# A change to a kernel

A Trainium2 kernel in raw Bass for eight cores. Each change is traced through the code before it is run; then its result is given, and at the end why.

## The inputs

From the reference program:

~~~python
kernel_name = 'mk_conv_preact_d4_conv_nchw1024_r4_341577'
~~~

The reference program's inputs, by name, type and shape, before any split over the cores:

~~~text
x: float32 [16, 256, 32, 32]
L0_conv_W: float32 [8, 32, 288]
L0_conv_b: float32 [8, 32]
L1_conv_weight: float32 [256, 256]
L1_conv_bias: float32 [256, 1]
L2_conv_w_qkv: float32 [768, 256]
L2_conv_w_lin: float32 [256, 256, 1, 1]
L2_conv_b_lin: float32 [256]
L3_conv_w_qkv: float32 [768, 256]
L3_conv_w_lin: float32 [256, 256, 1, 1]
L3_conv_b_lin: float32 [256]
~~~

## The kernel

This version passes the check below. Parts that the changes do not touch are left out, as marked.

~~~python
from collections import namedtuple
from contextlib import ExitStack
import concourse.bass as bass
import numpy as np
from concourse import mybir
F32 = mybir.dt.float32
ALU = mybir.AluOpType
ACT = mybir.ActivationFunctionType
AX = mybir.AxisListType
CORES = 8
P = 128
ALL_B, C, HH, WW = 16, 256, 32, 32
B = ALL_B // CORES
N = HH * WW
CH = C // P
GN_EPS = 1e-5
CG = 32
GH = P // CG
K = 3
TAPS = K * K
PADW = WW + K - 1
ROWS = 16
PART = ROWS + K - 1
PIECES = CH * 2
HEADS, D = 16, 16
I = D // 2
TOK4 = N // C
SCALE = D ** -0.5
BANK = 512
U = C // P
Q, KEY = 0, 1
SQ = 32
TB = P // SQ
S = SQ // TB
TL = 2
TH = SQ // TL
A, Bs = 0, 1
EVENTS = [("conv0", 0), ("conv0", 1), ("conv1", 0), ("conv1", 1), (A, 0), (A, 1)]
EV = {e: i for i, e in enumerate(EVENTS)}
Tile = namedtuple("Tile", "layer batch j t")
TILES = [Tile(layer, b, j, (layer * B + b) * TOK4 + j) for layer in (A, Bs) for b in range(B) for j in range(TOK4)]
LAST = len(TILES) - 1
ZEROS = 6
def tile(t):
# ... lines 45 to 57 stand in the diff
            return ctx.enter_context(nc.sbuf_tensor(name, shape, F32))
# ... lines 59 to 65 stand in the diff
        w0_sb = sb("w0_sb", [P, PIECES, TAPS + 1, CG])
        ones = sb("ones", [P, BANK])
        w1_sb = sb("w1_sb", [P, CH, C])
        wq_sb = sb("wq_sb", [P, 2, CH, 3 * C])
# ... lines 70 to 93 stand in the diff
        RA, RB, E = ([[sb(f"{n}{w}{i}", [P, U, C]) for i in range(2)] for w in (Q, KEY)] for n in ("RA", "RB", "E"))
        peak, total, rtotal = (sb(n, [P, 2, 2, U, HEADS]) for n in ("peak", "total", "rtotal"))
        KZ = [sb(f"KZ{i}", [P, D, U + 1, HEADS]) for i in range(2)]
        QZ = [sb(f"QZ{i}", [P, HEADS, U + 1, D]) for i in range(2)]
        KT = [sb(f"KT{i}", [P, TH, U * D, TL]) for i in range(2)]
        QT = [sb(f"QT{i}", [P, TH, U * HEADS, TL]) for i in range(2)]
        VT = [sb(f"VT{i}", [P, TH, D, TL]) for i in range(2)]
        o_sb = [sb(f"o_sb{i}", [P, D, U, HEADS]) for i in range(2)]
        lin_sb = [sb(f"lin_sb{i}", [P, CH, C]) for i in range(2)]
        V4 = sb("V4", [P, TB, TH, D, TL])
# ... lines 104 to 129 stand in the diff
        vt_done, v4_done = sem("vt_done"), sem("v4_done")
        add_done = (sem("addq_done"), sem("addk_done"))
        peak_done = (sem("peakq_done"), sem("peakk_done"))
        sub_done = (sem("subq_done"), sem("subk_done"))
        exp_done = (sem("expq_done"), sem("expk_done"))
        sum_done = (sem("sumq_done"), sem("sumk_done"))
        rsum_done = (sem("rsumq_done"), sem("rsumk_done"))
        div_done = (sem("divq_done"), sem("divk_done"))
        kt_done, qt_done = sem("kt_done"), sem("qt_done")
        ctx_sum, ctx_done, o_sum, o_done = sem("ctx_sum"), sem("ctx_done"), sem("o_sum"), sem("o_done")
# ... lines 140 to 147 stand in the diff
                for m in range(CH):
                    sp.dma_start(X[:, b, m, :], x[b, m * P:(m + 1) * P, :]).then_inc(x_loaded[b][m], 16)
            def load_pieces(b):
# ... lines 151 to 157 stand in the diff
            sp.dma_start(w1_sb[:], w1).then_inc(w1_loaded, 16)
            sp.dma_start(b1_sb[:], b1).then_inc(w1_loaded, 16)
            load_x(1)
            sp.dma_start(wq_sb[:, A], wq[:, A]).then_inc(attn_loaded[A], 16)
            sp.dma_start(rope_sb[:], rope).then_inc(attn_loaded[A], 16)
            sp.dma_start(wl_sb[:, A], wl[:, A]).then_inc(attn_loaded[A], 16)
            sp.dma_start(bl_sb[:], bl).then_inc(attn_loaded[A], 16)
            sp.dma_start(wq_sb[:, Bs], wq[:, Bs]).then_inc(attn_loaded[Bs], 16)
            sp.dma_start(wl_sb[:, Bs], wl[:, Bs]).then_inc(attn_loaded[Bs], 16)
            for t in TILES[:LAST]:
                if t.layer == Bs:
                    sp.wait_ge(out_done, t.t + 1)
                    sp.dma_start(y[t.batch, :, t.j * C:(t.j + 1) * C].rearrange("(m p) n -> p m n", p=P),
                                 lin_sb[t.t % 2][:]).then_inc(stored[t.t % 2], 16)
            t = TILES[LAST]
            for m in range(CH):
                sp.wait_ge(last_out, m + 1)
                sp.dma_start(y[t.batch, m * P:(m + 1) * P, t.j * C:(t.j + 1) * C], lin_sb[LAST % 2][:, m, :]
                             ).then_inc(stored[LAST % 2], 16)
            for i in range(2):
# ... lines 178 to 203 stand in the diff
                        for g in range(GH):
# ... lines 205 to 259 stand in the diff
            def q(t):
                pe.wait_ge(xn_dve, t.t // TOK4 + 1)
                bank_free(t, rot_done[Q])
                for u in range(U):
                    for k in range(CH):
                        last = pe.matmul(q_bank[t.t][:, u * C:(u + 1) * C],
                                         XQ[t.batch][:, k, t.j * C + u * P:t.j * C + (u + 1) * P],
                                         wq_sb[:, t.layer, k, 0:C], start=k == 0, stop=k == CH - 1)
                last.then_inc(q_done, 1)
            def kv(t):
                pe.wait_ge(xn_act, t.t // TOK4 + 1)
                bank_free(t, rot_done[KEY], vt_done)
                for u in range(U):
                    for k in range(CH):
                        last = pe.matmul(kv_pair[t.t][:, u * BANK:(u + 1) * BANK],
                                         XN[t.batch][:, k, t.j * C + u * P:t.j * C + (u + 1) * P],
                                         wq_sb[:, t.layer, k, C:3 * C], start=k == 0, stop=k == CH - 1)
                last.then_inc(kv_done, 1)
            def context(t):
# ... lines 279 to 282 left out
                for s in range(S):
                    for cg in range(TB):
                        tok = s * TB + cg
                        out = CT[cg * SQ:(cg + 1) * SQ, s * TB * D:(s + 1) * TB * D].rearrange("p (b e) -> p b e", b=TB)
                        last = pe.matmul(out, KT[t.t % 2][:, tok // TL, :, tok % TL], V4[:, :, tok // TL, :, tok % TL],
                                         start=True, stop=True, tile_position=(0, cg * SQ))
                last.then_inc(ctx_sum, 1)
            def attend(t):
# ... lines 291 to 297 left out
                for s in range(S):
                    for tb in range(TB):
                        tok = tb * S + s
                        out = OT[tb * SQ:(tb + 1) * SQ, s * TB * D:(s + 1) * TB * D].rearrange("p (b e) -> p b e", b=TB)
                        last = pe.matmul(out, QT[t.t % 2][:, tok // TL, :, tok % TL], C4[:, :, tok // TL, :, tok % TL],
                                         start=True, stop=True, tile_position=(0, tb * SQ))
                last.then_inc(o_sum, 1)
            def linear(t):
                if t.t:
                    pe.wait_ge(w_done, t.t)
                pe.wait_ge(o_done, t.t + 1)
                for m in range(CH):
                    for u in range(U):
                        last = pe.matmul(W[:, m * C:(m + 1) * C], wl_sb[:, t.layer, u, m * P:(m + 1) * P],
                                         o_sb[t.t % 2][:, :, u, :], start=u == 0, stop=u == U - 1)
                last.then_inc(lin_done, 1)
            pe.wait_ge(attn_loaded[A], 16 * 4)
# ... lines 315 to 356 stand in the diff
        @block.scalar
        def _(act):
            def normalize_pieces(b):
                act.wait_ge(x_norm_ready, b + 1)
# ... lines 361 to 368 stand in the diff
                act.wait_ge(norm_ready, EV["conv0", b] + 1)
                for m in range(CH):
                    normalize(EV["conv0", b], b, XN[b][:, m, :], X[:, b, m, :], m).then_inc(xn1_done, 1)
            for b in range(B):
                normalize_pieces(b)
            for b in range(B):
                pointwise_input(b)
            def attention_input(layer, b):
                if layer == A:
                    act.wait_ge(l1_done, b * 4 + 4)
                    e = EV["conv1", b]
                else:
                    act.wait_ge(kv_done, (b + 1) * TOK4)
                    e = EV[A, b]
                act.wait_ge(norm_ready, e + 1)
                for m in range(CH):
                    last = normalize(e, b, XN[b][:, m, :].rearrange("p (j c) -> p j c", j=TOK4),
                                     X[:, b, m, :].rearrange("p (c j) -> p j c", j=TOK4), m)
                last.then_inc(xn_act, 1)
# ... lines 388 to 390 left out
            def spread_v(t, squares):
# ... lines 392 to 395 left out
                for tb in squares:
                    rows = slice(tb * SQ, (tb + 1) * SQ)
                    last = act.activation(V4[rows, tb], VT[t.t % 2][rows], ACT.Copy)
                if squares[-1] == TB - 1:
                    last.then_inc(v4_done, 1)
            def spread_context(t):
# ... lines 402 to 404 left out
                for cg in range(TB):
                    rows = slice(cg * SQ, (cg + 1) * SQ)
                    last = act.activation(C4[rows, cg].rearrange("p a e b -> p a b e"),
                                          CT[rows, :].rearrange("p (s b e) -> p b s e", s=S, b=TB),
                                          ACT.Copy, scale=SCALE)
                last.then_inc(ctx_done, 1)
            def leave_linear(t):
                if t.t >= 2:
                    act.wait_ge(out_done, t.t - 1)
                if t.t >= B * TOK4 + 2:
                    act.wait_ge(stored[t.t % 2], 16 * ((t.t - B * TOK4) // 2))
                act.wait_ge(lin_done, t.t + 1)
                for m in range(CH):
                    last = act.activation(lin_sb[t.t % 2][:, m, :], W[:, m * C:(m + 1) * C], ACT.Identity,
                                          bias=bl_sb[:, t.layer, m:m + 1])
                last.then_inc(w_done, 1)
# ... lines 421 to 427 left out
            act.wait_ge(zeros_done, ZEROS)
            act.wait_ge(attn_loaded[A], 16 * 4)
            soften(TILES[0])
            exp(TILES[1], KEY)
            for t in TILES:
                n1, p, new = tile(t.t + 1), tile(t.t - 1), input_at(t)
                spread_context(t)
                if new and new[0] == Bs:
                    attention_input(*new)
                if n1:
                    soften(n1)
                if new and new[0] == A:
                    attention_input(*new)
                if p:
# ... lines 442 to 516 stand in the diff
                dve.tensor_tensor(X[:, b, m, :], X[:, b, m, :], TS[:, m, :], ALU.add).then_inc(res_done, 1)
            def conv0_stats(b, m):
                if b or m:
                    dve.wait_ge(res_pool, b * CH + m)
                else:
# ... lines 522 to 544 stand in the diff
            conv0_stats(0, 0)
            conv0_stats(0, 1)
            gn(EV["conv0", 0])
            for m in range(CH):
                trade(1, m)
            def attention_input(layer, b):
                if layer == Bs:
                    dve.wait_ge(q_done, (b + 1) * TOK4)
                e = EV["conv1" if layer == A else A, b]
                dve.wait_ge(norm_ready, e + 1)
                for m in range(CH):
                    for u in range(U):
                        last = dve.tensor_scalar(
# ... lines 558 to 560 left out
                last.then_inc(xn_dve, 1)
            def rotate(t, w):
# ... lines 563 to 574 left out
                dve.wait_ge(q_done if w == Q else kv_done, t.t + 1)
                dve.tensor_tensor(ra, src, cos, ALU.mult)
                dve.tensor_tensor(rb[x0], src[x1], sin[x0], ALU.mult)
                dve.tensor_tensor(rb[x1], src[x0], sin[x1], ALU.mult).then_inc(rot_done[w], 1)
            def softmax_axis(a, w):
                return a[:].rearrange("p u (m n) -> p u m n", n=D)
            def peaks(t, w):
                dve.wait_ge(add_done[w], t.t + 1)
                dve.tensor_reduce(peak[:, t.t % 2, w], softmax_axis(RA[w][t.t % 2], w), AX.X, ALU.max).then_inc(peak_done[w], 1)
            def sums(t, w):
                dve.wait_ge(exp_done[w], t.t + 1)
                dve.tensor_reduce(total[:, t.t % 2, w], softmax_axis(E[w][t.t % 2], w), AX.X, ALU.add).then_inc(sum_done[w], 1)
# ... lines 587 to 593 left out
            def transpose_k(t):
                if t.t >= 2:
                    dve.wait_ge(ctx_sum, t.t - 1)
                dve.wait_ge(div_done[KEY], t.t + 1)
                for u in range(U):
                    last = dve.transpose(KT[t.t % 2][:, :, u * D:(u + 1) * D, :].rearrange("p a d b -> p d a b"),
                                         KZ[t.t % 2][:, :, u:u + 2, :])
                last.then_inc(kt_done, 1)
            def transpose_q(t):
                if t.t >= 2:
                    dve.wait_ge(o_sum, t.t - 1)
                dve.wait_ge(div_done[Q], t.t + 1)
                for u in range(U):
                    last = dve.transpose(QT[t.t % 2][:, :, u * HEADS:(u + 1) * HEADS, :].rearrange("p a h b -> p h a b"),
                                         QZ[t.t % 2][:, :, u:u + 2, :])
                last.then_inc(qt_done, 1)
            def transpose_o(t):
                if t.t >= 2:
                    dve.wait_ge(lin_done, t.t - 1)
                dve.wait_ge(o_sum, t.t + 1)
                dve.transpose(o_sb[t.t % 2][:].rearrange("p e u h -> p e (u h)"),
                              OT.rearrange("p (t e) -> p e t", e=D)).then_inc(o_done, 1)
# ... lines 616 to 660 stand in the diff
                        rotate(n1, Q)
# ... lines 662 to 669 stand in the diff
                if t.t == 0:
                    rotate(third, KEY)
                if n1:
                    if t.t:
                        peaks(n1, Q)
                    sums(n1, KEY)
                if t.t == 0:
                    rotate(third, Q)
                    transpose_v(third)
                transpose_o(t)
                if n1:
# ... lines 681 to 690 stand in the diff
            for m in range(CH):
                dve.scalar_tensor_tensor(out=lin_sb[LAST % 2][:, m, :], in0=W[:, m * C:(m + 1) * C],
                                         scalar=bl_sb[:, t.layer, m:m + 1],
                                         in1=X[:, t.batch, m, t.j * C:(t.j + 1) * C],
                                         op0=ALU.add, op1=ALU.add).then_inc(last_out, 1)
        @block.gpsimd
# ... lines 697 to 715 stand in the diff
                pool.tensor_tensor(X[:, b, m, :], X[:, b, m, :], TS[:, m, :], ALU.add).then_inc(res_pool, 1)
            pool.wait_ge(half_done, 1)
            for b in range(B):
                x_gn(b)
            add_traded(0, 1)
            gn(EV["conv0", 0])
            for m in range(CH):
                add_traded(1, m)
            pool.wait_ge(zeros_done, ZEROS)
# ... lines 725 to 727 left out
            def rows(a):
# ... lines 729 to 731 left out
            def add(t, w):
                pool.wait_ge(rot_done[w], t.t + 1)
                ra = RA[w][t.t % 2][:]
                pool.tensor_tensor(ra, ra, RB[w][t.t % 2][:], ALU.add).then_inc(add_done[w], 1)
            def sub(t, w):
                pool.wait_ge(peak_done[w], t.t + 1)
                ra = rows(RA[w][t.t % 2][:])
                pool.tensor_tensor(ra, ra, spread(peak, t, w), ALU.subtract).then_inc(sub_done[w], 1)
            def divide(t, w):
                pool.wait_ge(rsum_done[w], t.t + 1)
                if t.t >= 2:
                    pool.wait_ge(qt_done if w == Q else kt_done, t.t - 1)
                i = t.t % 2
                out = (QZ if w == Q else KZ)[i][:, :, 0:U + 1:2, :].rearrange("p m u n -> p u m n")
                pool.tensor_tensor(out, rows(E[w][i][:]), spread(rtotal, t, w), ALU.mult).then_inc(div_done[w], 1)
            def residual(t):
                pool.wait_ge(w_done, t.t + 1)
                now = X[:, t.batch, :, t.j * C:(t.j + 1) * C]
                new = now if t.layer == A else lin_sb[t.t % 2][:]
                pool.tensor_tensor(new, lin_sb[t.t % 2][:], now, ALU.add).then_inc(out_done, 1)
            def each(stage, t):
                for w in (KEY, Q):
                    stage(t, w)
            first, second = TILES[0:2]
            for stage, t in ((add, first), (sub, first), (add, second)):
                each(stage, t)
            for w in (KEY, Q):
                divide(first, w)
# ... lines 760 to 776 stand in the diff
    import concourse.bacc as bacc
    from concourse.bass_utils import run_bass_kernel_spmd
    def halves(v):
        v = np.asarray(v)
        v = v.reshape(CH, P, -1).transpose(1, 0, 2)
        return np.ascontiguousarray(v[:, :, 0] if v.shape[2] == 1 else v)
    def qkv(w):
        q, k, v = np.asarray(w).reshape(HEADS, 3, D, C).transpose(1, 0, 2, 3)
        return halves(np.concatenate([a.reshape(C, C) for a in (q, k.transpose(1, 0, 2), v.transpose(1, 0, 2))]).T)
    def layers(of, *vs):
        return np.ascontiguousarray(np.stack([of(v) for v in vs], axis=1))
    tokens = np.arange(N, dtype=np.float32).reshape(U, P, TOK4).transpose(1, 2, 0)
    tokens = np.stack([tokens.reshape(SQ, TB, TOK4, U).transpose(1, 0, 2, 3).reshape(P, TOK4, U), tokens], axis=1)
    freq = (np.float32(1) / np.float32(10000) ** (np.arange(0, D, 2, dtype=np.float32) / np.float32(D))).astype(np.float32)
# ... lines 791 to 798 stand in the diff
    bias = np.zeros((CH, GH, CG, 1, CG), np.float32)
    bias[:, :, 0, 0, :] = np.asarray(L0_conv_b).reshape(CH, GH, CG)
    w0 = np.concatenate([w0, bias], axis=3)
    w0 = turned([w0[q // 2] for q in range(PIECES)])
    def pieces(image):
        image = np.pad(image, ((0, 0), (1, 1), (1, 1))).reshape(CH, GH, CG, PADW, PADW)
        rows = [image[q // 2, :, :, q % 2 * ROWS:q % 2 * ROWS + PART] for q in range(PIECES)]
        return turned(rows).reshape(P, PIECES, PART * PADW)
    shared = {
        "w0": np.ascontiguousarray(w0),
        "w1": halves(np.asarray(L1_conv_weight).T), "b1": halves(np.asarray(L1_conv_bias).reshape(C)),
# ... lines 810 to 816 stand in the diff
             "x": np.ascontiguousarray(images[core].reshape(B, C, N)), **shared} for core in range(CORES)]
    nc = bacc.Bacc("TRN2", target_bir_lowering=False, num_devices=1)
    args = [nc.dram_tensor(n, a.shape, mybir.dt.from_np(a.dtype), kind="ExternalInput").ap() for n, a in maps[0].items()]
    y = nc.dram_tensor("y", (B, C, N), F32, kind="ExternalOutput").ap()
    build(nc, *args, y)
    r = run_bass_kernel_spmd(nc, maps, core_ids=list(range(CORES)))
    return np.concatenate([r.results[core]["y"] for core in range(CORES)]).reshape(ALL_B, C, HH, WW)
~~~

## The check

Each version is built for the chip and then run in the instruction-level simulator with its race detector on. The run must end, and the outputs must be finite and agree with the reference within bounds. A version can fail by a data race, a semaphore race, a deadlock, NaN or inf, wrong values, a read of memory that it has not written, or a refusal by the build. The simulator fills memory that was never written with NaN and refuses most reads of bytes that still belong to an earlier tile. The race detector takes semaphore waits and drains, with what follows from them, as order. Queue order serves between TensorE's matmuls and transposes, except in the row-tile case below; on another engine it does not order a compute instruction's write after an earlier compute instruction's read, whatever the distance. It also counts as data races, when nothing orders them, two engines on one PSUM bank and 32-partition quadrant, reads included; two matmuls from different row tiles of one tiling mode into one bank and quadrant; and two Pool instructions in which different Q7 cores both read or both write the same 16 partitions, the cores being counted from each operand's start partition. A wait on an engine's compute instruction covers its earlier compute instructions. Most reads of SBUF or PSUM bytes last written under another tensor's name are refused, padding included.

## Change 1, to the kernel above

~~~diff
--- before.py
+++ after.py
@@ -45,13 +45,10 @@
     return TILES[t] if 0 <= t <= LAST else None
 def ends(t):
     return t and t.layer == A and t.j == TOK4 - 1
-def norm_at(t):
-    p3 = tile(t.t - 3)
-    return EV[A, p3.batch] if ends(p3) else None
 def input_at(t):
     p3 = tile(t.t - 3)
     return (A, 1) if t.t == 1 else (Bs, p3.batch) if ends(p3) else None
-def build(nc, xr, x, w0, w1, b1, wq, wl, bl, rope, group_in, y):
+def build(nc, xr, x, w0, w1, b1, wq, wl, bl, rope, y):
     ctx = ExitStack()
     with ctx:
         def sb(name, shape):
@@ -59,7 +56,6 @@
         def sem(name):
             return ctx.enter_context(nc.semaphore(name))
         X = sb("X", [P, B, CH, N])
-        group = sb("group", [P, 3, P])
         rope_sb = sb("rope_sb", [P, 2, TOK4, U, 2, D])
         b1_sb = sb("b1_sb", [P, CH])
         bl_sb = sb("bl_sb", [P, 2, CH])
@@ -70,24 +66,21 @@
         wl_sb = sb("wl_sb", [P, 2, CH, C])
         ne = len(EVENTS)
         bn6 = sb("bn6", [P, ne, CH, TOK4, 6])
-        mv = sb("mv", [P, ne, CH, 2])
-        gn_means = sb("gn_means", [P, ne, CH])
-        gn_d = sb("gn_d", [P, ne, CH])
-        gn_dd = sb("gn_dd", [P, ne, CH])
-        gn_dv = sb("gn_dv", [P, ne, CH])
-        gn_nm = sb("gn_nm", [P, ne, CH])
-        gn_ve = sb("gn_ve", [P, ne, CH])
-        mhalf = sb("mhalf", [P, CH])
-        norm = sb("norm", [P, ne, 2, CH])
+        stats = sb("stats", [P, ne, 2, SQ])
+        folded = sb("folded", [P, ne, 3, SQ])
+        group_mv = sb("group_mv", [P, ne, 2, TB])
+        group_ve = sb("group_ve", [P, ne, TB])
+        mhalf = sb("mhalf", [P, TB])
+        group_norm = sb("group_norm", [P, ne, 2, TB])
+        norm = sb("norm", [P, ne, 2, SQ])
         XR = [sb(f"XR{b}", [P, PIECES, PART, PADW]) for b in range(B)]
         x_bn6 = sb("x_bn6", [P, B, PIECES, 6])
-        x_mv = sb("x_mv", [P, B, PIECES, 2])
-        x_rhs = sb("x_rhs", [P, B, 2, 2, CH])
-        x_d = sb("x_d", [P, B, 2, CH])
-        x_dd = sb("x_dd", [P, B, 2, CH])
-        x_nm = sb("x_nm", [P, B, 2, CH])
-        x_ve = sb("x_ve", [P, B, 2, CH])
-        x_norm = sb("x_norm", [P, B, 2, 2, CH])
+        x_stats = sb("x_stats", [P, B, 2, 2, SQ])
+        x_folded = sb("x_folded", [P, B, 2, 3, SQ])
+        x_group_mv = sb("x_group_mv", [P, B, 2, TB])
+        x_group_ve = sb("x_group_ve", [P, B, TB])
+        x_group_norm = sb("x_group_norm", [P, B, 2, TB])
+        x_norm = sb("x_norm", [P, B, 2, 2, SQ])
         TS = sb("TS", [P, CH, N])
         XN = [sb(f"XN{b}", [P, CH, N]) for b in range(B)]
         XQ = [sb("XQ0", [P, CH, N])[:], TS[:]]
@@ -104,26 +97,27 @@
         C4 = sb("C4", [P, TB, TH, D, TL])
         pairs = [ctx.enter_context(nc.psum_tensor(f"pair{i}", [P, U * BANK], F32)) for i in range(4)]
         banks = [pair[:, c * BANK:(c + 1) * BANK] for pair in pairs for c in range(2)]
-        CV = pairs[0:CH]
-        QB, CT, OT, W, GN = banks[2:7]
-        kv_pair = [pairs[2 if t.t == 1 else 0] for t in TILES]
-        q_bank = [banks[7] if t.t == 1 else QB for t in TILES]
-        L1 = [OT, W, banks[7], CT]
+        CV = [pairs[b * CH:(b + 1) * CH] for b in range(B)]
+        L1 = [banks[b * 4:(b + 1) * 4] for b in range(B)]
+        QB, CT, OT, W = banks[2:6]
+        SPARE = banks[7]
+        kv_pair = [pairs[3 if t.t == 1 else 0] for t in TILES]
+        q_bank = [OT if t.t == 1 else QB for t in TILES]
         KV = [pair[:].rearrange("p (u w n) -> p u w n", u=U, w=2) for pair in kv_pair]
-        XGN = GN[:, 2 * ne * CH:2 * ne * CH + B * 2 * PIECES].rearrange("p (b k c m) -> p b k c m", b=B, k=2, c=2)
         xr_loaded = [[sem(f"xr_loaded{b}{q}") for q in range(PIECES)] for b in range(B)]
         x_loaded = [[sem(f"x_loaded{b}{m}") for m in range(CH)] for b in range(B)]
-        group_loaded, w0_loaded, w1_loaded = sem("group_loaded"), sem("w0_loaded"), sem("w1_loaded")
+        w0_loaded, w1_loaded = sem("w0_loaded"), sem("w1_loaded")
         attn_loaded = [sem(f"attn_loaded{layer}") for layer in (A, Bs)]
-        half_done, ones_done, zeros_done = sem("half_done"), sem("ones_done"), sem("zeros_done")
-        x_bn_done, x_aggr_done, x_gn_rhs, x_gn_sum = sem("x_bn_done"), sem("x_aggr_done"), sem("x_gn_rhs"), sem("x_gn_sum")
-        x_gn_diff, x_gn_sq, x_gn_var, x_gn_rstd = sem("x_gn_diff"), sem("x_gn_sq"), sem("x_gn_var"), sem("x_gn_rstd")
+        ones_done, half_done, counts_done, zeros_done = sem("ones_done"), sem("half_done"), sem("counts_done"), sem("zeros_done")
+        x_bn_done, x_aggr_done, x_fold_done, x_mv_done = sem("x_bn_done"), sem("x_aggr_done"), sem("x_fold_done"), sem("x_mv_done")
+        x_ve_done, x_rstd_done, x_shift_done = sem("x_ve_done"), sem("x_rstd_done"), sem("x_shift_done")
         x_norm_ready, x_normed_act, x_normed_dve = sem("x_norm_ready"), sem("x_normed_act"), sem("x_normed_dve")
         conv_done = sem("conv_done")
         ts_done = [sem(f"ts_done{m}") for m in range(CH)]
         res_done, res_pool = sem("res_done"), sem("res_pool")
-        bn_done, aggr_done, gn_rhs, gn_sum = sem("bn_done"), sem("aggr_done"), sem("gn_rhs"), sem("gn_sum")
-        gn_diff, gn_sq, gn_var, gn_rstd, norm_ready = sem("gn_diff"), sem("gn_sq"), sem("gn_var"), sem("gn_rstd"), sem("norm_ready")
+        bn_done = [sem(f"bn_done{e}") for e in range(ne)]
+        aggr_done, fold_done, mv_done = sem("aggr_done"), sem("fold_done"), sem("mv_done")
+        ve_done, rstd_done, shift_done, norm_ready = sem("ve_done"), sem("rstd_done"), sem("shift_done"), sem("norm_ready")
         xn1_done, l1_done, l1_sum = sem("xn1_done"), sem("l1_done"), sem("l1_sum")
         xn_act, xn_dve, kv_done, q_done = sem("xn_act"), sem("xn_dve"), sem("kv_done"), sem("q_done")
         rot_done = (sem("rotq_done"), sem("rotk_done"))
@@ -140,8 +134,6 @@
         lin_done, w_done, out_done, last_out = sem("lin_done"), sem("w_done"), sem("out_done"), sem("last_out")
         stored = [sem(f"stored{i}") for i in range(2)]
         block = ctx.enter_context(nc.Block())
-        def bn_count(e):
-            return sum(CH * (TOK4 if kind == A else 2) for kind, _ in EVENTS[:e + 1])
         @block.sync
         def _(sp):
             def load_x(b):
@@ -151,7 +143,6 @@
                 for q in range(PIECES):
                     sp.dma_start(XR[b][:, q].rearrange("p r c -> p (r c)"), xr[b, :, q, :]).then_inc(xr_loaded[b][q], 16)
             load_pieces(0)
-            sp.dma_start(group[:], group_in).then_inc(group_loaded, 16)
             sp.dma_start(w0_sb[:], w0).then_inc(w0_loaded, 16)
             load_pieces(1)
             load_x(0)
@@ -178,26 +169,11 @@
                 sp.wait_ge(stored[i], 16 * (B * TOK4 // 2 + (CH - 1) * (i == LAST % 2)))
         @block.tensor
         def _(pe):
-            def gn(e, k):
-                pe.wait_ge(gn_rhs, 2 * e + k + 1)
-                pe.matmul(GN[:, (2 * e + k) * CH:(2 * e + k + 1) * CH], group[:, 0], (gn_means, gn_dv)[k][:, e, :],
-                          start=True, stop=True).then_inc(gn_sum, 1)
-            def x_gn(b, k):
-                pe.wait_ge(x_gn_rhs, 2 * b + k + 1)
-                for c in range(2):
-                    pe.matmul(XGN[:, b, k, c], group[:, 0], x_rhs[:, b, k, c], start=True, stop=False)
-                    last = pe.matmul(XGN[:, b, k, c], group[:, 1 + c], x_rhs[:, b, k, 1 - c], start=False, stop=True)
-                last.then_inc(x_gn_sum, 1)
-            def grouped(b, taps):
-                if taps[0] == 0:
-                    pe.wait_ge(x_normed_act, (b + 1) * 2)
-                    pe.wait_ge(x_normed_dve, (b + 1) * 2)
-                    if b:
-                        for m in range(CH):
-                            pe.wait_ge(ts_done[m], b)
-                    else:
-                        pe.wait_ge(ones_done, 1)
-                for tap in taps:
+            def grouped(b):
+                pe.wait_ge(x_normed_act, (b + 1) * 2)
+                pe.wait_ge(x_normed_dve, (b + 1) * 2)
+                pe.wait_ge(w0_loaded, 16)
+                for tap in range(TAPS + 1):
                     kh, kw = divmod(tap, K)
                     for q in range(PIECES):
                         m, c = divmod(q, 2)
@@ -205,55 +181,34 @@
                             r = (g + q) % GH
                             rows = slice(r * CG, (r + 1) * CG)
                             image = XR[b][rows, q, kh:kh + ROWS, kw:kw + WW] if tap < TAPS else ones[rows, :]
-                            last = pe.matmul(CV[m][g * CG:(g + 1) * CG, c * BANK:(c + 1) * BANK], w0_sb[rows, q, tap, :],
+                            last = pe.matmul(CV[b][m][g * CG:(g + 1) * CG, c * BANK:(c + 1) * BANK], w0_sb[rows, q, tap, :],
                                              image, start=tap == 0, stop=tap == TAPS, tile_position=(r * CG, g * CG))
-                if taps[-1] == TAPS:
-                    last.then_inc(conv_done, 1)
-            def pointwise(b, q, ks=range(CH)):
-                mo, c = divmod(q, 2)
-                if ks[0] == 0:
-                    if b:
-                        pe.wait_ge(l1_sum, (b - 1) * 4 + q + 1)
-                    elif q == 3:
-                        pe.wait_ge(ts_done[1], B)
-                for k in ks:
-                    pe.wait_ge(xn1_done, b * CH + k + 1)
-                    last = pe.matmul(L1[q], w1_sb[:, k, mo * P:(mo + 1) * P],
-                                     XN[b][:, k, c * BANK:(c + 1) * BANK], start=k == 0, stop=k == CH - 1)
-                if ks[-1] == CH - 1:
+                last.then_inc(conv_done, 1)
+            def pointwise(b):
+                for m in range(CH):
+                    pe.wait_ge(ts_done[m], b + 1)
+                for q in range(4):
+                    mo, c = divmod(q, 2)
+                    for k in range(CH):
+                        pe.wait_ge(xn1_done, b * CH + k + 1)
+                        last = pe.matmul(L1[b][q], w1_sb[:, k, mo * P:(mo + 1) * P],
+                                         XN[b][:, k, c * BANK:(c + 1) * BANK], start=k == 0, stop=k == CH - 1)
                     last.then_inc(l1_done, 1)
-            flat0 = w0_sb[:].rearrange("p q t o -> p (q t o)")
-            def keep_clock(n, bank=QB):
+            def keep_clock(n, bank=SPARE):
                 for _ in range(n):
-                    pe.matmul(bank, flat0[:, 0:P], flat0[:, 0:BANK], start=True, stop=True)
-            pe.wait_ge(group_loaded, 16)
-            for k in range(2):
-                x_gn(0, k)
-            pe.wait_ge(w0_loaded, 16)
-            keep_clock(3, banks[7])
-            grouped(0, range(5))
-            x_gn(1, 0)
-            grouped(0, range(5, 7))
-            x_gn(1, 1)
-            grouped(0, range(7, TAPS + 1))
-            grouped(1, range(5))
-            gn(EV["conv0", 0], 0)
-            grouped(1, range(5, 7))
-            gn(EV["conv0", 0], 1)
-            grouped(1, range(7, TAPS + 1))
+                    pe.matmul(bank, ones[:, 0:P], ones[:], start=True, stop=True)
+            pe.wait_ge(ones_done, 1)
+            pe.wait_ge(xr_loaded[0][2], 16)
+            keep_clock(6)
+            for b in range(B):
+                grouped(b)
             pe.wait_ge(w1_loaded, 32)
-            for quarter in range(4):
-                pointwise(0, quarter)
-            for k in range(2):
-                gn(EV["conv0", 1], k)
-            keep_clock(4)
-            for k in range(2):
-                gn(EV["conv1", 0], k)
-            for quarter in range(2):
-                pointwise(1, quarter)
+            pointwise(0)
+            pe.wait_ge(ts_done[1], B)
+            keep_clock(5)
             def bank_free(t, *done):
                 if t.t == 1:
-                    pe.wait_ge(l1_sum, B * 4 - 1)
+                    pe.wait_ge(l1_sum, B * 4)
                 elif t.t:
                     for d in done:
                         pe.wait_ge(d, 1 if t.t == 2 else t.t)
@@ -315,42 +270,32 @@
             first, second, third = TILES[0:3]
             kv(first)
             q(first)
-            for quarter in range(2, 4):
-                pointwise(1, quarter)
+            pointwise(1)
             kv(second)
-            gn(EV["conv1", 1], 0)
             q(second)
-            gn(EV["conv1", 1], 1)
             kv(third)
             q(third)
             pe.wait_ge(attn_loaded[Bs], 16 * 2)
             for t in TILES:
-                n2, p, e = t.t and tile(t.t + 2), tile(t.t - 1), norm_at(t)
-                if e:
-                    gn(e, 0)
+                n2, p = t.t and tile(t.t + 2), tile(t.t - 1)
                 if t.t == LAST:
                     linear(p)
                 context(t)
                 if t.t == 0:
-                    pe.wait_ge(rot_done[Q], 2)
-                    keep_clock(2, banks[7])
+                    keep_clock(2, W)
                 if t.t == LAST:
-                    keep_clock(2, banks[7])
+                    keep_clock(2)
                 elif p:
                     linear(p)
                 if t.t == LAST - 1:
-                    keep_clock(2, banks[7])
-                if e:
-                    gn(e, 1)
-                elif n2:
+                    keep_clock(2)
+                if n2:
                     q(n2)
                 attend(t)
                 if t.t == 0:
-                    keep_clock(3, banks[7])
+                    keep_clock(3, W)
                 elif t.t >= LAST - 1:
-                    keep_clock(1, banks[7])
-                if e:
-                    q(n2)
+                    keep_clock(1)
                 if n2:
                     kv(n2)
             linear(TILES[LAST])
@@ -361,8 +306,8 @@
                 for q in range(2):
                     m, c = divmod(q, 2)
                     inside = XR[b][:, q, 1 - c:1 - c + ROWS + 1, 1:1 + WW]
-                    act.activation(inside, inside, ACT.Identity, bias=x_norm[:, b, 1, c, m:m + 1],
-                                   scale=x_norm[:, b, 0, c, m:m + 1]).then_inc(x_normed_act, 1)
+                    act.activation(inside, inside, ACT.Identity, bias=x_norm[:, b, c, 1, m:m + 1],
+                                   scale=x_norm[:, b, c, 0, m:m + 1]).then_inc(x_normed_act, 1)
             def normalize(e, b, dst, src, m):
                 return act.activation(dst, src, ACT.Identity, bias=norm[:, e, 1, m:m + 1], scale=norm[:, e, 0, m:m + 1])
             def pointwise_input(b):
@@ -442,75 +387,74 @@
                     leave_linear(p)
         @block.vector
         def _(dve):
-            def gn_start(e):
-                dve.wait_ge(bn_done, bn_count(e))
+            def gn_fold(e):
                 count = TOK4 if EVENTS[e][0] == A else 2
-                for m in range(CH):
-                    last = dve.bn_aggr(mv[:, e, m, :], bn6[:, e, m, 0:count, :])
+                dve.wait_ge(bn_done[e], CH * count)
+                for m in range(CH):
+                    last = dve.bn_aggr(stats[:, e, :, m], bn6[:, e, m, 0:count, :])
                 last.then_inc(aggr_done, 1)
                 dve.wait_ge(aggr_done, e + 1)
-                dve.tensor_copy(gn_means[:, e, :], mv[:, e, :, 0]).then_inc(gn_rhs, 1)
-            def gn_spread(e):
-                dve.wait_ge(gn_sum, 2 * e + 1)
-                mean = GN[:, 2 * e * CH:(2 * e + 1) * CH]
-                dve.tensor_tensor(gn_d[:, e, :], mv[:, e, :, 0], mean, ALU.subtract).then_inc(gn_diff, 1)
-                dve.tensor_scalar(gn_nm[:, e, :], mean, -1.0, None, ALU.mult)
-                dve.wait_ge(gn_diff, e + 1)
-                dve.tensor_tensor(gn_dd[:, e, :], gn_d[:, e, :], gn_d[:, e, :], ALU.mult).then_inc(gn_sq, 1)
-                dve.wait_ge(gn_sq, e + 1)
-                dve.tensor_tensor(gn_dv[:, e, :], gn_dd[:, e, :], mv[:, e, :, 1], ALU.add).then_inc(gn_rhs, 1)
+                dve.transpose(folded[:, e, 1:3], stats[:, e]).then_inc(fold_done, 1)
+                dve.wait_ge(fold_done, e + 1)
+                for g in range(TB):
+                    last = dve.bn_aggr(group_mv[:, e, :, g], folded[:, e, :, g * 8:(g + 1) * 8].rearrange("p s c -> p c s"))
+                last.then_inc(mv_done, 1)
+                dve.wait_ge(mv_done, e + 1)
+                dve.tensor_scalar(group_ve[:, e], group_mv[:, e, 1], GN_EPS, None, ALU.add).then_inc(ve_done, 1)
             def gn_end(e):
-                dve.wait_ge(gn_sum, 2 * e + 2)
-                dve.tensor_scalar(gn_ve[:, e, :], GN[:, (2 * e + 1) * CH:(2 * e + 2) * CH], GN_EPS, None,
-                                  ALU.add).then_inc(gn_var, 1)
+                dve.wait_ge(rstd_done, e + 1)
+                dve.scalar_tensor_tensor(out=group_norm[:, e, 1], in0=group_mv[:, e, 0], scalar=-1.0, in1=group_norm[:, e, 0],
+                                         op0=ALU.mult, op1=ALU.mult).then_inc(shift_done, 1)
+                dve.wait_ge(shift_done, e + 1)
+                dve.transpose(norm[:, e], group_norm[:, e].unsqueeze(3).to_broadcast([P, 2, TB, 8])).then_inc(norm_ready, 1)
             def gn(e):
-                gn_start(e)
-                gn_spread(e)
+                gn_fold(e)
                 gn_end(e)
             def half_stats(e, b, m, c):
-                dve.bn_stats(bn6[:, e, m, c, :], X[:, b, m, c * BANK:(c + 1) * BANK]).then_inc(bn_done, 1)
-            def x_stats(b):
+                dve.bn_stats(bn6[:, e, m, c, :], X[:, b, m, c * BANK:(c + 1) * BANK]).then_inc(bn_done[e], 1)
+            def x_fold(b):
                 for q in range(PIECES):
+                    m, c = divmod(q, 2)
                     dve.wait_ge(xr_loaded[b][q], 16)
                     dve.bn_stats(x_bn6[:, b, q, :], XR[b][:, q, 1:1 + ROWS, 1:1 + WW]).then_inc(x_bn_done, 1)
-            def x_gn_start(b):
-                dve.wait_ge(x_bn_done, PIECES * (b + 1))
-                for q in range(PIECES):
-                    last = dve.bn_aggr(x_mv[:, b, q, :], x_bn6[:, b, q:q + 1, :])
-                last.then_inc(x_aggr_done, 1)
-                dve.wait_ge(x_aggr_done, b + 1)
-                dve.tensor_copy(x_rhs[:, b, 0], x_mv[:, b, :, 0].rearrange("p (m c) -> p c m", m=CH)).then_inc(x_gn_rhs, 1)
-            def x_gn_spread(b):
-                dve.wait_ge(x_gn_sum, 2 * b + 1)
-                dve.wait_ge(x_gn_rhs, 2 * b + 1)
-                dve.scalar_tensor_tensor(out=x_d[:, b], in0=XGN[:, b, 0], scalar=-0.5, in1=x_rhs[:, b, 0],
-                                         op0=ALU.mult, op1=ALU.add).then_inc(x_gn_diff, 1)
-                dve.tensor_scalar(x_nm[:, b], XGN[:, b, 0], -0.5, None, ALU.mult)
-                dve.wait_ge(x_gn_diff, b + 1)
-                dve.tensor_tensor(x_dd[:, b], x_d[:, b], x_d[:, b], ALU.mult).then_inc(x_gn_sq, 1)
-                dve.wait_ge(x_gn_sq, b + 1)
-                dve.tensor_tensor(x_rhs[:, b, 1], x_dd[:, b], x_mv[:, b, :, 1].rearrange("p (m c) -> p c m", m=CH),
-                                  ALU.add).then_inc(x_gn_rhs, 1)
+                    dve.wait_ge(x_bn_done, PIECES * b + q + 1)
+                    dve.bn_aggr(x_stats[:, b, c, :, m], x_bn6[:, b, q:q + 1, :]).then_inc(x_aggr_done, 1)
+                dve.wait_ge(x_aggr_done, PIECES * (b + 1))
+                dve.transpose(x_folded[:, b, 0, 1:3], x_stats[:, b, 0])
+                for r in range(GH):
+                    here, there = (slice(i * SQ, (i + 1) * SQ) for i in (r, (r + 1) % GH))
+                    last = dve.transpose(x_folded[here, b, 1, 1:3], x_stats[there, b, 1])
+                last.then_inc(x_fold_done, 1)
+                dve.wait_ge(x_fold_done, b + 1)
+                for g in range(TB):
+                    last = dve.bn_aggr(x_group_mv[:, b, :, g],
+                                       x_folded[:, b, :, :, g * 8:(g + 1) * 8].rearrange("p k s c -> p k c s"))
+                last.then_inc(x_mv_done, 1)
+                dve.wait_ge(x_mv_done, b + 1)
+                dve.tensor_scalar(x_group_ve[:, b], x_group_mv[:, b, 1], GN_EPS, None, ALU.add).then_inc(x_ve_done, 1)
             def x_gn_end(b):
-                dve.wait_ge(x_gn_sum, 2 * b + 2)
-                dve.tensor_scalar(x_ve[:, b], XGN[:, b, 1], 0.5, GN_EPS, ALU.mult, ALU.add).then_inc(x_gn_var, 1)
-            def x_gn(b):
-                x_gn_start(b)
-                x_gn_spread(b)
-                x_gn_end(b)
+                dve.wait_ge(x_rstd_done, b + 1)
+                dve.scalar_tensor_tensor(out=x_group_norm[:, b, 1], in0=x_group_mv[:, b, 0], scalar=-1.0,
+                                         in1=x_group_norm[:, b, 0], op0=ALU.mult, op1=ALU.mult).then_inc(x_shift_done, 1)
+                dve.wait_ge(x_shift_done, b + 1)
+                dve.transpose(x_norm[:, b, 0], x_group_norm[:, b].unsqueeze(3).to_broadcast([P, 2, TB, 8]))
+                for r in range(GH):
+                    here, there = (slice(i * SQ, (i + 1) * SQ) for i in (r, (r + 1) % GH))
+                    last = dve.transpose(x_norm[there, b, 1], x_group_norm[here, b].unsqueeze(3).to_broadcast([SQ, 2, TB, 8]))
+                last.then_inc(x_norm_ready, 1)
             def normalize_pieces(b):
                 dve.wait_ge(x_norm_ready, b + 1)
                 for q in range(2, PIECES):
                     m, c = divmod(q, 2)
                     inside = XR[b][:, q, 1 - c:1 - c + ROWS + 1, 1:1 + WW]
-                    dve.tensor_scalar(inside, inside, x_norm[:, b, 0, c, m:m + 1], x_norm[:, b, 1, c, m:m + 1],
+                    dve.tensor_scalar(inside, inside, x_norm[:, b, c, 0, m:m + 1], x_norm[:, b, c, 1, m:m + 1],
                                       ALU.mult, ALU.add).then_inc(x_normed_dve, 1)
             def trade(b, m):
                 if b:
                     dve.wait_ge((res_done, res_pool)[m], 1)
                 dve.wait_ge(conv_done, b + 1)
                 dve.transpose(TS[:, m, :].rearrange("p (w o) -> p w o", w=WW),
-                              CV[m][:].rearrange("p (h w) -> p w h", h=HH)).then_inc(ts_done[m], 1)
+                              CV[b][m][:].rearrange("p (h w) -> p w h", h=HH)).then_inc(ts_done[m], 1)
             def add_traded(b, m):
                 dve.wait_ge(ts_done[m], b + 1)
                 dve.wait_ge(x_loaded[b][m], 16)
@@ -522,23 +466,20 @@
                     dve.wait_ge(res_done, 1)
                 for c in range(2):
                     half_stats(EV["conv0", b], b, m, c)
-            def pointwise_sum(b, quarters):
-                for q in quarters:
-                    m, c = divmod(q, 2)
-                    now = X[:, b, m, c * BANK:(c + 1) * BANK]
-                    dve.wait_ge(l1_done, b * 4 + q + 1)
-                    dve.scalar_tensor_tensor(out=now, in0=L1[q], scalar=b1_sb[:, m:m + 1], in1=now,
-                                             op0=ALU.add, op1=ALU.add).then_inc(l1_sum, 1)
-            def pointwise_stats(b, quarters):
-                for q in quarters:
-                    dve.wait_ge(l1_sum, b * 4 + q + 1)
-                    half_stats(EV["conv1", b], b, *divmod(q, 2))
-            x_stats(0)
-            x_gn(0)
-            normalize_pieces(0)
-            x_stats(1)
-            x_gn(1)
-            normalize_pieces(1)
+            def pointwise_sum(b, q):
+                m, c = divmod(q, 2)
+                now = X[:, b, m, c * BANK:(c + 1) * BANK]
+                dve.wait_ge(l1_done, b * 4 + q + 1)
+                dve.scalar_tensor_tensor(out=now, in0=L1[b][q], scalar=b1_sb[:, m:m + 1], in1=now,
+                                         op0=ALU.add, op1=ALU.add).then_inc(l1_sum, 1)
+            def pointwise_stats(b, q):
+                dve.wait_ge(l1_sum, b * 4 + q + 1)
+                half_stats(EV["conv1", b], b, *divmod(q, 2))
+            dve.wait_ge(counts_done, 3)
+            for b in range(B):
+                x_fold(b)
+                x_gn_end(b)
+                normalize_pieces(b)
             for m in range(CH):
                 trade(0, m)
             add_traded(0, 0)
@@ -616,45 +557,43 @@
             def statistics(t):
                 dve.wait_ge(out_done, t.t + 1)
                 for m in range(CH):
-                    dve.bn_stats(bn6[:, EV[A, t.batch], m, t.j, :], X[:, t.batch, m, t.j * C:(t.j + 1) * C]).then_inc(bn_done, 1)
+                    dve.bn_stats(bn6[:, EV[A, t.batch], m, t.j, :], X[:, t.batch, m, t.j * C:(t.j + 1) * C]).then_inc(bn_done[EV[A, t.batch]], 1)
             dve.wait_ge(w1_loaded, 32)
             dve.wait_ge(attn_loaded[A], 16 * 4)
+            for q in range(2):
+                pointwise_sum(0, q)
+                pointwise_stats(0, q)
             conv0_stats(1, 0)
-            pointwise_sum(0, range(2))
+            for q in range(2, 4):
+                pointwise_sum(0, q)
+                pointwise_stats(0, q)
             conv0_stats(1, 1)
-            gn_start(EV["conv0", 1])
-            pointwise_sum(0, range(2, 4))
-            gn_spread(EV["conv0", 1])
-            pointwise_stats(0, range(2))
+            gn_fold(EV["conv0", 1])
+            gn_fold(EV["conv1", 0])
             gn_end(EV["conv0", 1])
-            pointwise_stats(0, range(2, 4))
-            gn(EV["conv1", 0])
+            gn_end(EV["conv1", 0])
             attention_input(A, 0)
             first, second, third = TILES[0:3]
-            pointwise_sum(1, range(2))
-            pointwise_stats(1, range(2))
             rotate(first, KEY)
             rotate(first, Q)
             transpose_v(first)
             peaks(first, KEY)
             peaks(first, Q)
-            pointwise_sum(1, range(2, 4))
-            pointwise_stats(1, range(2, 4))
-            gn_start(EV["conv1", 1])
+            for q in range(4):
+                pointwise_sum(1, q)
+                pointwise_stats(1, q)
+            gn_fold(EV["conv1", 1])
             sums(first, KEY)
+            gn_end(EV["conv1", 1])
             rotate(second, KEY)
-            gn_spread(EV["conv1", 1])
             sums(first, Q)
             rotate(second, Q)
-            gn_end(EV["conv1", 1])
             peaks(second, KEY)
             transpose_v(second)
             transpose_k(first)
             peaks(second, Q)
             for t in TILES:
-                n1, pp, e, new = tile(t.t + 1), tile(t.t - 2), norm_at(t), input_at(t)
-                if e:
-                    gn_spread(e)
+                n1, pp, new = tile(t.t + 1), tile(t.t - 2), input_at(t)
                 if n1:
                     if t.t > 1:
                         rotate(n1, KEY)
@@ -662,8 +601,6 @@
                         transpose_v(n1)
                     if t.t:
                         peaks(n1, KEY)
-                    if e:
-                        gn_end(e)
                 transpose_q(t)
                 if new:
                     attention_input(*new)
@@ -681,10 +618,12 @@
                     sums(n1, Q)
                 if pp and pp.layer == A:
                     statistics(pp)
+                if ends(pp):
+                    gn_fold(EV[A, pp.batch])
                 if n1:
                     transpose_k(n1)
                 if ends(pp):
-                    gn_start(EV[A, pp.batch])
+                    gn_end(EV[A, pp.batch])
             t = TILES[LAST]
             dve.wait_ge(lin_done, LAST + 1)
             dve.wait_ge(stored[LAST % 2], 16 * (B * TOK4 // 2 - 1))
@@ -697,19 +636,18 @@
         def _(pool):
             pool.memset(ones[:], 1.0).then_inc(ones_done, 1)
             pool.memset(mhalf[:], -0.5).then_inc(half_done, 1)
+            pool.memset(stats[:], 0.0).then_inc(counts_done, 1)
+            pool.memset(x_stats[:], 0.0).then_inc(counts_done, 1)
+            pool.memset(folded[:, :, 0], 1.0)
+            pool.memset(x_folded[:, :, :, 0], 1.0).then_inc(counts_done, 1)
             for zeros in (*(z[:, :, 1, :] for z in KZ + QZ), V4[:], C4[:]):
                 pool.memset(zeros, 0.0).then_inc(zeros_done, 1)
             def x_gn(b):
-                pool.wait_ge(x_gn_var, b + 1)
-                pool.tensor_tensor(x_norm[:, b, 0], x_ve[:, b], mhalf[:].unsqueeze(1).to_broadcast([P, 2, CH]),
-                                   ALU.pow).then_inc(x_gn_rstd, 1)
-                pool.wait_ge(x_gn_rstd, b + 1)
-                pool.tensor_tensor(x_norm[:, b, 1], x_nm[:, b], x_norm[:, b, 0], ALU.mult).then_inc(x_norm_ready, 1)
+                pool.wait_ge(x_ve_done, b + 1)
+                pool.tensor_tensor(x_group_norm[:, b, 0], x_group_ve[:, b], mhalf[:], ALU.pow).then_inc(x_rstd_done, 1)
             def gn(e):
-                pool.wait_ge(gn_var, e + 1)
-                pool.tensor_tensor(norm[:, e, 0, :], gn_ve[:, e, :], mhalf[:], ALU.pow).then_inc(gn_rstd, 1)
-                pool.wait_ge(gn_rstd, e + 1)
-                pool.tensor_tensor(norm[:, e, 1, :], gn_nm[:, e, :], norm[:, e, 0, :], ALU.mult).then_inc(norm_ready, 1)
+                pool.wait_ge(ve_done, e + 1)
+                pool.tensor_tensor(group_norm[:, e, 0], group_ve[:, e], mhalf[:], ALU.pow).then_inc(rstd_done, 1)
             def add_traded(b, m):
                 pool.wait_ge(ts_done[m], b + 1)
                 pool.wait_ge(x_loaded[b][m], 16)
@@ -760,17 +698,17 @@
                 sub(second, w)
             gn(EV["conv1", 1])
             for t in TILES:
-                n1, pp, e = tile(t.t + 1), tile(t.t - 2), norm_at(t)
+                n1, pp = tile(t.t + 1), tile(t.t - 2)
                 if pp:
                     residual(pp)
                 if n1:
                     if t.t:
                         each(add, n1)
-                    if e:
-                        gn(e)
                     if t.t:
                         each(sub, n1)
                     each(divide, n1)
+                if ends(pp):
+                    gn(EV[A, pp.batch])
             residual(TILES[LAST - 1])
 def kernel(x, L0_conv_W, L0_conv_b, L1_conv_weight, L1_conv_bias, L2_conv_w_qkv, L2_conv_w_lin, L2_conv_b_lin,
            L3_conv_w_qkv, L3_conv_w_lin, L3_conv_b_lin):
@@ -791,8 +729,6 @@
     angle = tokens[..., None] * freq
     cos, sin = np.cos(angle), np.sin(angle)
     rope = np.stack([np.concatenate([cos, cos], axis=-1), np.concatenate([-sin, sin], axis=-1)], axis=-2).astype(np.float32)
-    in_group = np.kron(np.eye(P // 8, dtype=np.float32), np.full((8, 8), 1 / 8, np.float32))
-    groups = np.stack([in_group, np.roll(in_group, CG, axis=0), np.roll(in_group, -CG, axis=0)], axis=1)
     def turned(parts):
         return np.stack([np.concatenate([parts[q][(r - q) % GH] for r in range(GH)]) for q in range(PIECES)], axis=1)
     w0 = np.asarray(L0_conv_W).reshape(CH, GH, CG, CG, TAPS).transpose(0, 1, 3, 4, 2)
@@ -810,7 +746,7 @@
         "wq": layers(qkv, L2_conv_w_qkv, L3_conv_w_qkv),
         "wl": layers(lambda w: halves(np.asarray(w).reshape(C, C).T), L2_conv_w_lin, L3_conv_w_lin),
         "bl": layers(halves, L2_conv_b_lin, L3_conv_b_lin),
-        "rope": np.ascontiguousarray(rope), "group_in": np.ascontiguousarray(groups),
+        "rope": np.ascontiguousarray(rope),
     }
     images = np.asarray(x).reshape(CORES, B, C, HH, WW)
     maps = [{"xr": np.stack([pieces(image) for image in images[core]]),
~~~

### Trace

1. The diff, hunk by hunk.
 - `norm_at` and the `group_in` argument go; `group` goes from SBUF.
 - SBUF gains `stats`, `folded`, `group_mv`, `group_ve`, `group_norm` and their `x_` twins; `mhalf`, `norm` and `x_norm` change shape.
 - PSUM: `CV[b]` takes pairs 0,1 or 2,3; `L1[b]` takes banks 0-3 or 4-7; QB, CT, OT, W stay banks 2-5; `SPARE` is bank 7; tile 1 uses pair 3 and OT.
 - Semaphores: `bn_done` per event; `fold_done`, `mv_done`, `ve_done`, `rstd_done`, `shift_done`, `counts_done` and x twins replace the matmul chain.
 - SP drops one load. TensorE loses `gn`/`x_gn`; `grouped`, `pointwise`, `keep_clock` are rewritten.
 - ACT: `x_norm` index order changes.
 - VectorE: statistics go by `bn_aggr` and `transpose`; `gn_fold`/`gn_end` replace three stages; the call order changes.
 - Pool: four new memsets; `gn` is now one pow; in the loop `gn` moves after `divide`.
 - Host: `groups` goes.

2. Space. Main tensors per partition: X 16384, w0 5120, ones 2048, w1 2048, wq 12288, rope 2048, wl 4096, XR 19584, TS 8192, XN 16384, XQ0 8192, RA/RB/E 24576, KZ+QZ 12288, KT+QT 16384, VT, o_sb and lin 12288, V4+C4 16384, bn6 1152, peak group 1536: 180992 bytes. The new statistics tensors add roughly 10 KB, giving about 191 KB against the 208 KiB that the Trainium skill's SBUF page gives as usable. It fits.

3. Is the grouping arithmetic right? `dve.transpose(folded[:, e, 1:3], stats[:, e])` works in 32x32 blocks, so row m of each block receives the 32 means and variances of channel half m. `folded[:, e, 0]` is 1, so eight (1, mean, var) triples aggregate to a group of eight channels. Transposing `group_norm[:, e].unsqueeze(3).to_broadcast([P, 2, TB, 8])` gives `norm[p, k, m]` = the value of group (p mod 32)//8 from row m. For x, piece q=2m+c holds channel block (r-q)%4 at row block r; with c=1 the rows come from r+1, so both give r-2m. The mapping holds.

4. Are bytes unwritten? Rows 2 to 31 of `folded` come from zeroed `stats` columns; their variance is 0, plus 1e-5 before the pow, so they stay finite. VectorE waits `dve.wait_ge(counts_done, 3)`; the third increment is on the last Pool memset and covers the unsignalled `folded` memset. `mhalf` is covered by `pool.wait_ge(half_done, 1)`. Closed.

5. PSUM. `keep_clock(6)` writes bank 7 before `grouped(1)` does, both on TensorE. In `grouped`, each bank and output block g has one row tile r=(g+q)%4, so row tiles do not mix. `trade(0)` reads banks 0-3 while `grouped(1)` fills 4-7. `pointwise(0)` waits `ts_done[m]` ≥ 1 before reusing banks 0-3; `keep_clock(5)` waits `ts_done[1]` ≥ 2 before bank 7. `kv(first)` rewrites banks 0,1 after `xn_act` ≥ 1, which ACT gives after `norm_ready` ≥ 3, from VectorE after all of `pointwise_sum(0)`. `kv(second)` into banks 6,7 waits `l1_sum` ≥ 8. No collision shows.

6. TS as XQ[1]. VectorE later writes TS in `attention_input(A, 1)`; Pool's last TS read gives `res_pool` 3, and `conv0_stats(1, 1)` waited for 1*2+1 = 3. Closed.

7. The early handshakes. x: VectorE's `x_gn_end(b)` waits `x_rstd_done` b+1; Pool runs `for b in range(B): x_gn(b)` first, needing only `x_ve_done`. Fine. Event 0: VectorE folds, Pool gets `ve_done` 1 after `add_traded(0, 1)`, which needs `ts_done[1]` from an earlier VectorE instruction. Fine. Events 1 and 2: VectorE folds both, then `gn_end` waits `rstd_done` 2 and 3. The Pool lines directly after `pool.wait_ge(zeros_done, ZEROS)` are left out; `rstd_done` can come only from Pool's `gn`, and events 1 and 2 belong between event 0 and event 3, consistent with that place.

8. Event 3, conv1 of batch 1. The new VectorE order is: `peaks(first, Q)`, four `pointwise_sum`/`pointwise_stats`, `gn_fold(EV["conv1", 1])`, `sums(first, KEY)`, `gn_end(EV["conv1", 1])`, then `rotate(second, KEY)`, `sums(first, Q)`, `rotate(second, Q)`. With e=3, `gn_end` begins `dve.wait_ge(rstd_done, e + 1)`, so VectorE stops there until `rstd_done` is 4.

9. Where does Pool raise `rstd_done` to 4? Its printed order is `add` first, `sub` first, `add` second, then per axis `divide(first, w)` and `sub(second, w)`, then `gn(EV["conv1", 1])`. The first `add` of the second tile is `add(second, KEY)`, since `each` takes KEY first. It waits `rot_done[KEY]` ≥ 2. That semaphore is incremented only in VectorE's `rotate`; at this point only `rotate(first, KEY)` has run, so it is 1. The second increment is `rotate(second, KEY)`, queued behind the `gn_end` of step 8.

10. Can another path satisfy either wait? Old `gn_end` only read `gn_sum` from TensorE and raised `gn_var`; Pool itself made `norm_ready`. VectorE did not wait on Pool there, and old `gn_end` stood after `rotate(second, Q)` besides. The new `gn_end` adds the Pool dependency and is moved ahead of the rotations. Could the left-out Pool lines hold an earlier `gn` for event 3? That would wait `ve_done` 4, which VectorE gives after `peaks(first, KEY)`; that peak needs `add_done` from Pool's `add(first, KEY)`, placed after those lines. It would block as well. Both queues run in order, so the wait at the head stops all behind it.

11. Is the cycle reached? `kv(first)` and `q(first)` need event 2 only; `pointwise(1)` follows on TensorE and needs `norm_ready` 2 through ACT. `sums(first, KEY)` needs ACT's exponential after Pool's `sub(first)`, which precedes `add(second)`. All of these can finish, so VectorE reaches `gn_end` and Pool reaches `add(second, KEY)`.

12. The tile loop. Pool now calls `gn` after `each(divide, n1)` at the tile two past a layer-A batch end, and VectorE calls `gn_end` after `transpose_k(n1)`, whose `div_done` Pool has given by then. That pair has a consistent order; only the event 3 pair does not.

13. Forecast: the storage, grouping arithmetic and bank moves close on the printed lines. The certain fault on every schedule is the ring in which VectorE waits for `rstd_done` 4, Pool waits for `rot_done[KEY]` 2, and each producer sits behind the other's wait. No earlier race or bad value was found, so the run should stop in deadlock.

Verdict before the run: it deadlocks (chance of passing: 3 in 100).

### Result

The version deadlocked.

~~~text
DeadlockException: Deadlock detected!
simulate(): machine quiescent with 69 timeline(s) still parked — deadlock:
  core 0 I-1935: parked on SemWait { wait: SyncWait { sync_type: semaphore, id: 164, ant_name: Some("subk_done"), wait_mode: sem_ge_imm, wait_value: Some(2), wait_reg: None }, receive_overhead_ns: 8 }
  core 0 I-2479: parked on SemWait { wait: SyncWait { sync_type: semaphore, id: 145, ant_name: Some("rstd_done"), wait_mode: sem_ge_imm, wait_value: Some(4), wait_reg: None }, receive_overhead_ns: 7 }
[cut]
~~~

## Trying a fix

Steps 8 to 10 found this ring: `rstd_done` 4 is VectorE's wait in `gn_end(EV["conv1", 1])`; the parked `subk_done` 2 is ACT's `exp(TILES[1], KEY)`, downstream of Pool's blocked `add(second, KEY)`. The message is cut. Pool's `gn` also follows `sub(second, Q)`, so `gn_end` must follow `peaks(second, Q)`, beyond the rotations.

~~~diff
--- before.py
+++ after.py
@@ -585,5 +585,4 @@
             gn_fold(EV["conv1", 1])
             sums(first, KEY)
-            gn_end(EV["conv1", 1])
             rotate(second, KEY)
             sums(first, Q)
@@ -593,4 +592,5 @@
             transpose_k(first)
             peaks(second, Q)
+            gn_end(EV["conv1", 1])
             for t in TILES:
                 n1, pp, new = tile(t.t + 1), tile(t.t - 2), input_at(t)
~~~

VectorE now issues both rotations and both peaks of the second tile before it waits for `rstd_done` 4, so Pool can finish its adds, divides and subtracts and reach `gn`. The first consumer of `norm_ready` 4 is `attention_input(A, 1)` in iteration 1, which still follows. Counts and storage stay the same. The later `gn_fold`/`gn_end` pairs already agree with Pool. What remains is a race or a wrong value in the tile loop that the deadlock kept from running. Chance of passing: 84 in 100.

The patched version passed the check.

The run confirms that the ring is gone and that nothing behind it fails the check; the patched version was not run on a chip. The patch cures the fault but gives up the early place of `gn_end(EV["conv1", 1])`. "`gn_end` must follow `peaks(second, Q)`" holds only while Pool's order stands: by the printed waits `gn` could follow `each(sub, first)` instead. That `exp` waits for `subk_done` rests on left-out lines.

## Why change 1 failed

The deciding rule is the code's waits plus engine queues that the PSUM page of the Trainium skill calls strict FIFO: a wait can end only if neither its producer nor anything ahead of that producer in its queue needs, directly or through other engines, an instruction behind the wait. In the earlier kernel Pool's order was the same, but `gn_end` waited only for TensorE's `gn_sum`, so VectorE reached both peaks of the second tile without Pool's `gn`. A chip would hang as well: the skill's page on debugging hangs names unsatisfiable semaphore waits as a cause.

The trace in hindsight. The forecast before the first run was right, and steps 8 and 9 decided it. Step 4's words "the last Pool memset" hold only among the four new ones: the third `counts_done` increment is on the `x_folded` memset, and the six `zeros` memsets follow it, which changes nothing in the argument. Step 2's sum recounts to 180992 bytes and the new statistics tensors to 9616, so "roughly 10 KB" stands.

Step 7 placed events 1 and 2 in left-out Pool lines, which was a guess. The result fits it: VectorE reaches the parked wait only after its waits for 2 and 3. Step 10 covered an unseen early `gn` for event 3 by showing that it would block too. It did not go on to Pool's `sub(second, KEY)` and `sub(second, Q)`, which also stand before that `gn` and need VectorE's peaks, so moving `gn_end` behind the rotations alone would have left a ring. Steps 3 to 6 and 12 named no other fault, and the patched version, which keeps those lines, passes.

To carry over. When a stage that only fed another engine is changed to wait for that engine's answer, or is moved earlier in its queue, list the answer and everything that stands before it on the other queue, and check that none of it needs, directly or through other engines, an instruction behind the new wait.
